# Transformer layer: block-scaled 16-head attention, then a top-two expert feed-forward network

A Trainium2 kernel in Tile, and a series of changes to it. Each change is traced through the code, then its result is given.

The main loop runs once per head and 128-row query tile, then twice more to drain. TensorE writes scores into `s` pairs, VectorE takes maxima, ScalarE exponentiates, and the probabilities, split into fp16 high and low parts, are transposed by DMAs on `nc.sync` into `PT` and `PTL`. `pv_unit` multiplies them with `V` some iterations later, while `fill` projects queries, keys and values for coming tiles and heads; finished heads go to `ot_d`, except the last, which stays on chip in `O15`. A second loop over 4 blocks and 11 chunks runs the experts, with output projection, layer norms and routing of later blocks placed between chunks. Tile derives the semaphores from reads and writes, engine streams follow the code under `tc.manual_schedule()`, and most large SBUF tiles share tag `x` of `kqv` (`NX` slots) while PSUM has three `s` pairs and one `pj` and one `pv` bank.

## The inputs

The reference program's inputs, by name, type and shape:

~~~text
L0_attn_x: float32 [1, 2048, 256]
L0_attn_wq_codes: float32 [256, 2048]
L0_attn_wq_scales: float32 [8, 2048]
L0_attn_bq: float32 [2048]
L0_attn_wk_codes: float32 [256, 2048]
L0_attn_wk_scales: float32 [8, 2048]
L0_attn_bk: float32 [2048]
L0_attn_wv_codes: float32 [256, 2048]
L0_attn_wv_scales: float32 [8, 2048]
L0_attn_bv: float32 [2048]
L0_attn_wo_codes: float32 [2048, 256]
L0_attn_wo_scales: float32 [64, 256]
L0_attn_bo: float32 [256]
L0_ffn_Wr: float32 [256, 8]
L0_ffn_Wg: float32 [8, 256, 176]
L0_ffn_Wu: float32 [8, 256, 176]
L0_ffn_Wd: float32 [8, 176, 256]
~~~

## The kernel

This version passes the check below.

~~~python
from contextlib import ExitStack
import concourse.bass as bass
import concourse.tile as tile
from concourse import bass_isa, mybir
from concourse.masks import make_identity
from concourse._compat import with_exitstack
F32 = mybir.dt.float32
F32R = mybir.dt.float32r
BF = mybir.dt.bfloat16
HP = mybir.dt.float16
I32 = mybir.dt.int32
U32 = mybir.dt.uint32
AF = mybir.ActivationFunctionType
ALU = mybir.AluOpType
AX = mybir.AxisListType
PSUM = bass.MemoryType.PSUM
DRAM = bass.MemoryType.DRAM
S = 2048
D = 256
NH = 16
F = NH * 128
NT = S // 128
E = 8
I = 176
EI = E * I
NCH = EI // 128
EPS = 1e-5
ISQ = 1.0 / 128.0 ** 0.5
XS = 1024.0
PS = 16384.0
NX = 22
@with_exitstack
def sandwich(
    ctx: ExitStack,
    tc: tile.TileContext,
    x: bass.AP,
    wq_codes: bass.AP,
    wq_scales: bass.AP,
    bq: bass.AP,
    wk_codes: bass.AP,
    wk_scales: bass.AP,
    bk: bass.AP,
    wv_codes: bass.AP,
    wv_scales: bass.AP,
    bv: bass.AP,
    wo_codes: bass.AP,
    wo_scales: bass.AP,
    bo: bass.AP,
    wr: bass.AP,
    wg: bass.AP,
    wu: bass.AP,
    wd: bass.AP,
    sel8: bass.AP,
    out: bass.AP,
):
    nc = tc.nc
    const = ctx.enter_context(tc.tile_pool(name="const", bufs=1))
    dram = ctx.enter_context(tc.tile_pool(name="dram", bufs=1, space=DRAM))
    ot_d = [dram.tile([128, 2, NH - 1, 2, 256], HP, name=f"ot_d{b}") for b in range(4)]
    nhalf = const.tile([128, 4], F32)
    nc.gpsimd.memset(nhalf, -0.5)
    bT = const.tile([128, 3, NH], F32)
    bqs = const.tile([128, 2, NH], F32)
    sig = const.tile([128, 4, 3], F32)
    ssc = const.tile([128, 2], F32)
    sgv = const.tile([128, 1], F32)
    def rstd_of(mv, n, pool):
        v = pool.tile([128, n], F32, name="ln_v")
        nc.vector.tensor_scalar(v, mv[:, :, 1], EPS, None, ALU.add)
        r = pool.tile([128, n], F32, name="ln_r")
        nc.gpsimd.tensor_tensor(r, v, nhalf[:, :n], ALU.pow)
        return r
    manual = ctx.enter_context(tc.manual_schedule())
    ident = const.tile([128, 128], F32)
    iota8 = const.tile([128, 8], F32)
    one3 = const.tile([3, 128], F32)
    bvT = bT[:, 2]
    bv3 = const.tile([128, NH, 3], BF)
    rst = const.tile([128, 2, E], F32)
    rw = const.tile([128, 2, 2, E], F32R)
    res = const.tile([128, 2, NH], F32)
    def tail_consts(i):
        if i == 0:
            nc.sync.dma_start(out=rst, in_=wr.rearrange("(kc p) e -> p kc e", p=128))
            nc.gpsimd.iota(iota8, [[1, 8]], base=0, channel_multiplier=0,
                           allow_small_or_imprecise_dtypes=True)
        else:
            nc.gpsimd.tensor_copy(bv3[:, :, 0], bvT)
            nc.gpsimd.tensor_tensor(res[:, 0], bvT, bv3[:, :, 0], ALU.subtract)
            nc.gpsimd.tensor_copy(bv3[:, :, 1], res[:, 0])
            nc.gpsimd.tensor_tensor(res[:, 1], res[:, 0], bv3[:, :, 1], ALU.subtract)
            nc.gpsimd.tensor_copy(bv3[:, :, 2], res[:, 1])
            nc.gpsimd.tensor_copy(rw[:, 0], rst)
            nc.gpsimd.tensor_tensor(rw[:, 1], rst, rw[:, 0].bitcast(F32), ALU.subtract)
    small = ctx.enter_context(tc.tile_pool(name="small", bufs=4))
    proj_ctx = ExitStack()
    xpool = proj_ctx.enter_context(tc.tile_pool(name="xT", bufs=1, side="right"))
    xnT = xpool.tile([128, NT, 4, 128], HP)
    wpool = proj_ctx.enter_context(tc.tile_pool(name="w", bufs=2, side="right"))
    stage = proj_ctx.enter_context(tc.tile_pool(name="stage", bufs=1, side="right"))
    W = {}
    raw = {}
    def load_w(p, which, piece):
        codes, scales = {
            "q": (wq_codes, wq_scales),
            "k": (wk_codes, wk_scales),
            "v": (wv_codes, wv_scales),
        }[which]
        cols = bass.ts(p, 256)
        if piece == 0:
            raw[(p, which)] = (
                stage.tile([128, 2, 256], F32, name="st_s"),
                stage.tile([128, 2, 256], F32, name="st_c"),
            )
        sc, cd = raw[(p, which)]
        if piece < 4:
            sv = scales.rearrange("(kc b) n -> b kc n", b=4)
            nc.gpsimd.dma_start(
                out=sc[32 * piece : 32 * piece + 32],
                in_=sv[piece : piece + 1, :, cols].to_broadcast([32, 2, 256]),
            )
        else:
            kc = piece - 4
            nc.gpsimd.dma_start(out=cd[:, kc], in_=codes[bass.ts(kc, 128), cols])
    def weight_steps(h, t):
        if h % 2 == 1:
            v_at, p = 3, (h + 3) // 2
        else:
            v_at, p = None, h // 2 + 1
        if p >= NH // 2:
            return
        if h == 0:
            plan = {
                1: ("v", (0, 1, 2)), 2: ("v", (3, 4, 5)), 14: ("q", (0, 1, 2)),
                15: ("q", (3, 4, 5)),
            }
            plan.update({6 + i: ("k", (i,)) for i in range(6)})
            done = {5: "v", 13: "k"}
        elif v_at is None:
            plan = {i: ("k", (i,)) for i in range(6)}
            plan.update({8 + i: ("q", (i,)) for i in range(6)})
            done = {7: "k", 15: "q"}
        else:
            plan = {v_at + i: ("v", (i,)) for i in range(6)}
            done = {v_at + 7: "v"}
        if h == 1 and t == 1:
            dequant(1, "q")
        if t in plan:
            which, pieces = plan[t]
            for i in pieces:
                load_w(p, which, i)
        if t in done:
            dequant(p, done[t])
    IX = {"q": 0, "k": 1, "v": 2}
    def scale_s(which):
        f = sig[:, 2, IX[which] : IX[which] + 1]
        ps, sc, cd = raw[(0, which)]
        nc.scalar.activation(sc, ps, AF.Copy, scale=f)
        raw[(0, which)] = (sc, cd)
    def dequant(p, which):
        sc, cd = raw.pop((p, which))
        f = sig[:, 2, IX[which] : IX[which] + 1]
        if p > 0:
            nc.gpsimd.tensor_scalar(sc, sc, f, 1.0, ALU.mult, ALU.mult)
        w = wpool.tile([128, 2, 256], BF, name="w" + which)
        nc.gpsimd.tensor_tensor(w, cd, sc, ALU.mult)
        W[(p, which)] = w
    psA = ctx.enter_context(tc.tile_pool(name="psA", bufs=1, space=PSUM))
    psS = ctx.enter_context(tc.tile_pool(name="psS", bufs=3, space=PSUM))
    def s_pair():
        return psS.tile([128, 2, 512], F32, name="s", tag="s", bufs=3)
    kqv = ctx.enter_context(tc.tile_pool(name="kqv", bufs=2))
    soft_ctx, pt_ctx = ExitStack(), ExitStack()
    K = {}
    Q = {}
    V = {}
    pending = []
    def flush():
        while pending:
            pending.pop(0)()
    def proj_psum(tag):
        if tag == "s":
            return s_pair()[:, 0]
        return psA.tile([128, 512], F32, name="pj", tag=tag)
    KP = {}
    def kq_tile(which, h, b):
        if which == "q":
            return kqv.tile([128, 2, 512], HP, name="qT", bufs=3)
        if b % 2 == 0:
            KP[h] = kqv.tile([128, 2, 2, 512], HP, name="kT", tag="x", bufs=NX)
        return KP[h][:, b % 2]
    def proj_qk(which, h, b, tag="pj", wide=None):
        w = W[(h // 2, which)]
        bias = bqs[:, IX[which], h : h + 1]
        ps = proj_psum(tag)
        col = bass.ts(h % 2, 128)
        n = 0
        for kc in range(2):
            for hl in range(2):
                nc.tensor.matmul(
                    ps, w[:, kc, col], xnT[:, 4 * b : 4 * b + 4, hl * 2 + kc, :],
                    start=(n == 0), stop=(n == 3),
                )
                n += 1
        t = kq_tile(which, h, b)
        if wide is None:
            nc.scalar.activation(t[:, 0, :], ps, AF.Identity, bias=bias)
            pending.append(lambda: nc.vector.scalar_tensor_tensor(
                t[:, 1, :], ps, bias, t[:, 0, :], ALU.add, ALU.subtract
            ))
        else:
            t32 = wide.tile([128, 512], F32, name="t32")
            nc.scalar.activation(t32, ps, AF.Identity, bias=bias)
            nc.gpsimd.tensor_copy(t[:, 0, :], t32)
            nc.gpsimd.tensor_tensor(t[:, 1, :], t32, t[:, 0, :], ALU.subtract)
        (Q if which == "q" else K)[(h, b)] = t
    def proj_v(p, t0, n, tag="pj", wide=None):
        w = W[(p, "v")]
        ps = proj_psum(tag)
        for j in range(n):
            i = 0
            for kc in range(2):
                for hl in range(2):
                    nc.tensor.matmul(
                        ps[:, bass.ts(j, 256)], xnT[:, t0 + j, hl * 2 + kc, :],
                        w[:, kc, :], start=(i == 0), stop=(i == 3),
                    )
                    i += 1
        if t0 % 4 == 0:
            V[(p, t0 // 4)] = kqv.tile([128, 2, 4, 256], HP, name="v", tag="x", bufs=NX)
        v = V[(p, t0 // 4)]
        sl = slice(t0 % 4, t0 % 4 + n)
        psv = ps[:, : n * 256].rearrange("p (t d) -> p t d", d=256)
        if wide is None:
            nc.scalar.copy(v[:, 0, sl, :], psv)
            pending.append(lambda: nc.vector.tensor_tensor(
                v[:, 1, sl, :], psv, v[:, 0, sl, :], ALU.subtract
            ))
        else:
            t32 = wide.tile([128, 512], F32, name="t32")[:, : n * 256].rearrange(
                "p (t d) -> p t d", d=256
            )
            nc.scalar.copy(t32, psv)
            nc.gpsimd.tensor_copy(v[:, 0, sl, :], t32)
            nc.gpsimd.tensor_tensor(v[:, 1, sl, :], t32, v[:, 0, sl, :], ALU.subtract)
    wo = []
    wo_raw = {}
    so = wo_scales.rearrange("(h b) n -> b h n", b=4)
    co = wo_codes.rearrange("(h p) n -> p h n", p=128)
    with tc.tile_pool(name="start", bufs=4) as st:
        xv = x.rearrange("b (c p t) d -> p (b c) t d", p=128, t=4)
        xts = [st.tile([128, 4, D], F32, name="xt") for c in range(4)]
        s8 = st.tile([8, 2, 128], F32, bufs=1)
        smax = st.tile([128, 3, 128], F32, bufs=1)
        b48 = st.tile([48, 128], F32, bufs=1)
        sc8 = st.tile([8, 3, 256], F32, bufs=1)
        nc.scalar.dma_start(out=s8, in_=sel8)
        for c in range(4):
            nc.sync.dma_start(out=xts[c], in_=xv[:, c])
        for i, scales in enumerate((wq_scales, wk_scales, wv_scales)):
            nc.scalar.dma_start(
                out=smax[:, i], in_=scales.rearrange("b (c n) -> (b c) n", n=128)
            )
        for i, bias in enumerate((bq, bk, bv)):
            nc.scalar.dma_start(
                out=b48[16 * i : 16 * i + 16], in_=bias.rearrange("(h p) -> h p", p=128)
            )
        cds = {}
        for i, (which, codes, scales) in enumerate(
            (("k", wk_codes, wk_scales), ("q", wq_codes, wq_scales), ("v", wv_codes, wv_scales))
        ):
            nc.gpsimd.dma_start(out=sc8[:, i], in_=scales[:, 0:256])
            cd = st.tile([128, 2, 256], F32, name="cd0", bufs=3)
            nc.sync.dma_start(
                out=cd, in_=codes.rearrange("(kc p) n -> p kc n", p=128)[:, :, 0:256]
            )
            cds[which] = (i, cd)
        for q in range(4):
            hs = slice(4 * q, 4 * q + 4)
            wc = kqv.tile([128, 4, D], F32, name="woc", tag="x", bufs=NX)
            nc.sync.dma_start(out=wc, in_=co[:, hs])
            ws = kqv.tile([128, 4, D], F32, name="wos", tag="x", bufs=NX)
            for b in range(4):
                nc.sync.dma_start(
                    out=ws[32 * b : 32 * b + 32],
                    in_=so[b : b + 1, hs].to_broadcast([32, 4, D]),
                )
            wo_raw[q] = (ws, wc)
        nc.gpsimd.memset(one3, 1.0)
        make_identity(nc, ident)
        def scale_bcast(which, ps):
            i, cd = cds[which]
            for kc in range(2):
                nc.tensor.matmul(
                    ps[:, bass.ts(kc, 256)], s8[:, kc], sc8[:, i], start=True, stop=True
                )
            sc = st.tile([128, 2, 256], F32, name="sc0", bufs=3)
            raw[(0, which)] = (ps.rearrange("p (k n) -> p k n", k=2), sc, cd)
        sm = st.tile([128, 8], F32, bufs=1)
        t3 = st.tile([3, 6], F32, bufs=1)
        sgp = {}
        def sig_bias():
            ps = psA.tile([128, 512], F32, name="bps", tag="pj")
            nc.tensor.transpose(ps[:, :48], b48, ident[:48, :48])
            sgp["b"] = ps
        def sig_local():
            ps = sgp["b"][:, :48].rearrange("p (i h) -> p i h", i=3)
            nc.vector.tensor_reduce(
                sm[:, 3:5], ps[:, 0:2], AX.X, ALU.max, apply_absolute_value=True
            )
            nc.vector.scalar_tensor_tensor(
                sm[:, 0:2], sm[:, 3:5], 1.0 / XS, sm[:, 0:2], ALU.mult, ALU.max
            )
            nc.vector.tensor_copy(bT, ps)
        def sig_rows():
            ps = psA.tile([128, 512], F32, name="smt", tag="pj")
            nc.tensor.transpose(ps[:3, :128], sm[:, 0:3], ident)
            sgp["t"] = ps
        def sig_pow():
            nc.vector.tensor_reduce(t3[:, 0:1], sgp["t"][:3, :128], AX.X, ALU.max)
            nc.vector.tensor_scalar(t3[:, 1:2], t3[:, 0:1], 1e-30, None, ALU.max)
            nc.vector.tensor_scalar(
                t3.bitcast(I32)[:, 2:3], t3.bitcast(I32)[:, 1:2], 0x7F800000, None,
                ALU.bitwise_and,
            )
            nc.vector.tensor_scalar(t3[:, 3:6], ident[:3, :3], t3[:, 2:3], None, ALU.mult)
            ps = psA.tile([128, 512], F32, name="sgb", tag="pj")
            nc.tensor.matmul(ps[:, :3], one3, t3[:, 3:6], start=True, stop=True)
            sgp["s"] = ps
        def sig_all():
            nc.vector.tensor_scalar(sig[:, 0], sgp["s"][:, :3], 0.125, None, ALU.mult)
            nc.vector.reciprocal(sig[:, 1], sig[:, 0])
            nc.vector.tensor_scalar(sig[:, 2], sig[:, 1], 1.0 / XS, None, ALU.mult)
        def sig_rest():
            for i in range(2):
                nc.vector.tensor_scalar(
                    bqs[:, i], bT[:, i], sig[:, 1, i : i + 1], None, ALU.mult
                )
            nc.vector.scalar_tensor_tensor(
                ssc[:, 0:1], sig[:, 0, 0:1], ISQ, sig[:, 0, 1:2], ALU.mult, ALU.mult
            )
            nc.vector.tensor_scalar(ssc[:, 1:2], ssc[:, 0:1], -1.0, None, ALU.mult)
        mvs, rs, nbs, xns, xps = {}, {}, {}, {}, {}
        def ln0_stats(c, between=None):
            mvs[c] = st.tile([128, 4, 2], F32, name="mv")
            bs = st.tile([128, 4, 6], F32, name="bs")
            for t in range(4):
                nc.vector.bn_stats(bs[:, t], xts[c][:, t, :])
            if between is not None:
                between()
            for t in range(4):
                nc.vector.bn_aggr(mvs[c][:, t, :], bs[:, t])
            v = st.tile([128, 4], F32, name="v0")
            nc.vector.tensor_scalar(
                v, mvs[c][:, :, 1], EPS, 1.0 / (XS * XS), ALU.add, ALU.mult
            )
            rs[c] = st.tile([128, 4], F32, name="r0")
            nc.gpsimd.tensor_tensor(rs[c], v, nhalf, ALU.pow)
        def ln0_nb(c):
            nbs[c] = st.tile([128, 4], F32, name="nb0")
            nc.vector.scalar_tensor_tensor(
                nbs[c], mvs[c][:, :, 0], -1.0, rs[c], ALU.mult, ALU.mult
            )
        def ln0_norm(c, eng):
            xns[c] = st.tile([128, 4, D], F32, name="xn", bufs=4)
            for t in range(4):
                r = rs[c][:, t : t + 1]
                if eng is nc.scalar:
                    nc.scalar.activation(
                        xns[c][:, t, :], xts[c][:, t, :], AF.Identity,
                        bias=nbs[c][:, t : t + 1], scale=r,
                    )
                else:
                    eng.tensor_scalar(
                        xns[c][:, t, :], xts[c][:, t, :], mvs[c][:, t, 0:1], r,
                        ALU.subtract, ALU.mult,
                    )
        def ln0_tr(c):
            xps[c] = s_pair()
            for t in range(4):
                for kc in range(2):
                    nc.tensor.transpose(
                        xps[c][:, kc, bass.ts(t, 128)], xns[c][:, t, bass.ts(kc, 128)], ident
                    )
        def xn_part(c, hl):
            return xnT[:, 4 * c : 4 * c + 4, 2 * hl : 2 * hl + 2, :].rearrange(
                "p t k q -> p k t q"
            )
        def ln0_high(c):
            nc.scalar.copy(
                xn_part(c, 0), xps[c].rearrange("p k (t q) -> p k t q", q=128)
            )
        def ln0_low(c):
            nc.vector.tensor_tensor(
                xn_part(c, 1), xps[c].rearrange("p k (t q) -> p k t q", q=128),
                xn_part(c, 0), ALU.subtract,
            )
        kq_ps = s_pair()
        scale_bcast("k", kq_ps[:, 0])
        scale_bcast("q", kq_ps[:, 1])
        sig_bias()
        ln0_stats(0)
        ln0_stats(1)
        nc.vector.tensor_reduce(sm[:, 0:3], smax, AX.X, ALU.max)
        sig_local()
        sig_rows()
        ln0_norm(0, nc.vector)
        ln0_tr(0)
        ln0_nb(1)
        sig_pow()
        ln0_norm(1, nc.scalar)
        ln0_tr(1)
        scale_bcast("v", psA.tile([128, 512], F32, name="scv", tag="pv"))
        ln0_stats(2)
        sig_all()
        ln0_high(0)
        scale_s("k")
        dequant(0, "k")
        ln0_low(0)
        sig_rest()
        ln0_stats(3, lambda: ln0_nb(2))
        ln0_high(1)
        scale_s("q")
        dequant(0, "q")
        ln0_norm(2, nc.scalar)
        ln0_low(1)
        ln0_tr(2)
        ln0_norm(3, nc.vector)
        ln0_high(2)
        proj_qk("k", 0, 0)
        flush()
        ln0_low(2)
        scale_s("v")
        ln0_tr(3)
        ln0_high(3)
        dequant(0, "v")
        proj_qk("q", 0, 0, "pv")
        flush()
        ln0_low(3)
        proj_qk("k", 0, 1, "s")
        flush()
        proj_qk("k", 0, 2)
        proj_qk("k", 0, 3, "pv")
        flush()
    pt = pt_ctx.enter_context(tc.tile_pool(name="pt", bufs=3, reuse_waits="tile"))
    soft = soft_ctx.enter_context(tc.tile_pool(name="soft", bufs=2, reuse_waits="tile"))
    PT, PTL = {}, {}
    def scores_half(h, t, half, m):
        q = Q[(h, t // 4)]
        qc = bass.ts(t % 4, 128)
        s = s_pair()
        for j in range(2):
            k = K[(h, 2 * half + j)]
            nc.tensor.matmul(s[:, j, :], q[:, 0, qc], k[:, 0, :], start=True, stop=False)
            nc.tensor.matmul(s[:, j, :], q[:, 0, qc], k[:, 1, :], start=False, stop=False)
        for j in range(2):
            k = K[(h, 2 * half + j)]
            nc.tensor.matmul(s[:, j, :], q[:, 1, qc], k[:, 0, :], start=False, stop=True)
        nc.vector.tensor_reduce(m[:, half : half + 1], s, AX.XY, ALU.max)
        return s
    def negmax(m):
        nc.vector.tensor_scalar(
            m[:, 2:3], m[:, 0:1], m[:, 1:2], ssc[:, 1:2], ALU.max, ALU.mult
        )
    def softmax(pair, m):
        p = soft.tile([128, S], F32, name="p")
        for i, s in enumerate(pair):
            nc.scalar.activation(
                p[:, bass.ts(i, 1024)], s,
                AF.Exp, bias=m[:, 2:3], scale=ssc[:, 0:1], accum_out=m[:, 3 + i : 4 + i],
            )
        return p
    def recip(m):
        nc.vector.tensor_scalar(
            m[:, 5:6], m[:, 3:4], m[:, 4:5], 1.0 / PS, ALU.add, ALU.mult
        )
        nc.vector.reciprocal(m[:, 6:7], m[:, 5:6])
    def high_part(h, t, m, p):
        ph = kqv.tile([128, S], HP, name="ph", tag="x", bufs=NX)
        nc.scalar.activation(ph, p, AF.Copy, scale=m[:, 6:7])
        if t % 2 == 0:
            PT[(h, t // 2)] = pt.tile([128, 2, 16, 128], HP, name="pth")
        nc.sync.dma_start_transpose(
            out=PT[(h, t // 2)][:, t % 2], in_=ph
        )
        return ph
    LOW = {}
    def low_half(half, h, t, m, p, ph):
        if half == 0:
            LOW[(h, t)] = kqv.tile([128, S], HP, name="pl", tag="x", bufs=NX)
        pl = LOW[(h, t)]
        cs = bass.ts(half, 1024)
        nc.vector.scalar_tensor_tensor(
            pl[:, cs], p[:, cs], m[:, 6:7], ph[:, cs], ALU.mult, ALU.subtract
        )
        if half == 1:
            if t % 2 == 0:
                PTL[(h, t // 2)] = pt.tile([128, 2, 16, 128], HP, name="ptl")
            nc.sync.dma_start_transpose(
                out=PTL[(h, t // 2)][:, t % 2], in_=LOW.pop((h, t))
            )
    pvps = {}
    O15 = {}
    def halves(t):
        return t.rearrange("p (f q) -> p f q", f=2)
    PV_ORDER = [(c, i) for c in range(16) for i in (0, 1)]
    PV_ORDER += [(c, 2) for c in range(16)]
    def pv_part(h, b, e):
        if e == 0:
            pvps[(h, b)] = psA.tile([128, 512], F32, name="pv")
        ps = pvps[(h, b)]
        dc = bass.ts(h % 2, 128)
        f = e // 4
        for n in range(12 * (e % 4), 12 * (e % 4) + 12):
            c, i = PV_ORDER[n]
            d = (PTL if i == 2 else PT)[(h, 2 * b + f)]
            nc.tensor.matmul(
                ps[:, bass.ts(f, 256)], V[(h // 2, c // 4)][:, i % 2, c % 4, dc],
                d[:, :, c, :], start=(n == 0), stop=(n == 47),
            )
        if e == 7:
            if h == NH - 1:
                o = kqv.tile([128, 2, 2, 256], HP, name="o_last", tag="x", bufs=NX)
                O15[b] = o
            else:
                o = soft.tile([128, 2, 2, 256], HP, name="o", bufs=1)
            if (h, b) == (NH - 1, 3):
                ps2 = halves(ps)
                nc.scalar.activation(o[:, :, 0, :], ps2, AF.Copy, scale=1.0 / PS)
                nc.vector.scalar_tensor_tensor(
                    o[:, :, 1, :], ps2, 1.0 / PS, o[:, :, 0, :], ALU.mult, ALU.subtract
                )
            else:
                t32 = soft.tile([128, 512], F32, name="t32")
                nc.scalar.activation(t32, ps, AF.Copy, scale=1.0 / PS)
                nc.gpsimd.tensor_copy(o[:, :, 0, :], halves(t32))
                nc.gpsimd.tensor_tensor(
                    o[:, :, 1, :], halves(t32), o[:, :, 0, :], ALU.subtract
                )
            if h < NH - 1:
                nc.gpsimd.dma_start(
                    out=ot_d[b][:, :, h].rearrange("p f l q -> p f (l q)"),
                    in_=o.rearrange("p f l q -> p f (l q)"),
                )
    QK = {0: ("q", 0, 1), 2: ("k", 1, 0), 4: ("q", 0, 2), 6: ("k", 1, 1),
          8: ("q", 0, 3), 10: ("k", 1, 2), 12: ("q", 1, 0), 14: ("k", 1, 3)}
    V0 = (6, 8, 12, 14)
    LASTQ = {0: 1, 1: 2, 4: 3}
    def fill(h, t):
        p = h // 2
        if h == 0 and t < 4:
            proj_v(0, V0[t], 2, "pv", wide=soft)
            if t == 1:
                proj_v(0, 10, 2, wide=soft)
        if h == NH - 1:
            if t in LASTQ:
                proj_qk("q", h, LASTQ[t], wide=soft)
        elif t in QK:
            kind, dh, b = QK[t]
            if h + dh < NH:
                proj_qk(kind, h + dh, b, wide=soft)
        elif h % 2 == 0:
            if t == 1 and h > 0:
                proj_v(p, 14, 1, wide=soft)
            elif t == 3 and h > 0:
                proj_v(p, 15, 1, wide=soft)
            elif t >= 5 and p + 1 < NH // 2:
                if h > 0 or t > 7:
                    proj_v(p + 1, (t - 5) // 2, 1, wide=soft)
                elif t == 7:
                    proj_v(p + 1, 0, 2, wide=soft)
        elif p + 1 < NH // 2:
            proj_v(p + 1, 6 + t // 2, 1, wide=soft)
    def pv_unit(u):
        n, e = divmod(u - PVLAG, 8)
        if 0 <= n < 4 * NH:
            pv_part(n // 4, n % 4, e)
    def dequant_wo(j):
        sc, cd = wo_raw[j // 2]
        if j % 4 == 0:
            wo.append(kqv.tile([128, 8, D], BF, name="wo", tag="x", bufs=NX))
        hs = slice(2 * (j % 4), 2 * (j % 4) + 2)
        rs = slice(2 * (j % 2), 2 * (j % 2) + 2)
        nc.gpsimd.tensor_tensor(wo[j // 4][:, hs], cd[:, rs], sc[:, rs], ALU.mult)
    def bias_row():
        pb = psA.tile([128, 512], F32, name="pb", tag="pj")
        for h in range(NH):
            nc.tensor.matmul(
                pb[:3, :D], bv3[:, h, :], wo[h // 8][:, h % 8, :],
                start=(h == 0), stop=(h == NH - 1),
            )
        b3 = small.tile([3, D], F32, name="b3", bufs=1)
        nc.scalar.copy(b3, pb[:3, :D])
        return b3
    def bias_row2(b3):
        pb2 = psA.tile([128, 512], F32, name="pb2", tag="pj")
        nc.tensor.matmul(pb2[:, :D], one3, b3, start=True, stop=True)
        nc.vector.tensor_copy(crow, pb2[:, :D])
    def split_piece(dst, stg, on_pool):
        nc.scalar.copy(dst[0], stg)
        eng = nc.gpsimd if on_pool else nc.vector
        eng.tensor_tensor(dst[1], stg, dst[0].bitcast(F32), ALU.subtract)
    gu_raw = {}
    def load_gu(src, i, pool, tag, bufs, eng=None):
        kc, eh = divmod(i, 2)
        stg = pool.tile([128, 4, I], F32, name="gu_raw", tag=tag, bufs=bufs)
        (eng or nc.sync).dma_start(
            out=stg,
            in_=src.rearrange("e (kc p) i -> kc p e i", p=128)[kc][:, 4 * eh : 4 * eh + 4],
        )
        return stg
    def split_gu(dst, i, stg, on_pool):
        kc, eh = divmod(i, 2)
        cs = slice(64 * eh, 64 * eh + 64)
        split_piece(
            (dst[:, 0, kc, :, cs], dst[:, 1, kc, :, cs]),
            stg.rearrange("p e i -> p (e i)").rearrange("p (r c) -> p c r", c=NCH), on_pool,
        )
    OIN = {}
    def load_oi(b, half, j, tag="x", eng=None):
        n = 4 if j < 3 else 3
        oi = kqv.tile([128, n, 2, 256], HP, name="oi", tag=tag, bufs=NX)
        (eng or nc.sync).dma_start(
            out=oi.rearrange("p h l q -> p (h l q)"),
            in_=ot_d[b][:, half, 4 * j : 4 * j + n].rearrange("p h l q -> p (h l q)"),
        )
        OIN[(b, half, j)] = [oi[:, hh] for hh in range(n)]
    PVLAG = 9
    NS = NH * NT
    prev = None
    gw, crow, brow = None, None, None
    gst = {}
    AT, MV, XT, CT = {}, {}, {}, {}
    OPS = {}
    def aux_psum(shape, dtype, name, tag):
        if tag == "s":
            return psS.tile(shape, dtype, name=name + "_s", tag="s", bufs=3)
        return psA.tile(shape, dtype, name=name, tag=tag)
    def op_mm(b, half, js, tag="pj", part=3):
        if js[0] == 0:
            if half == 0:
                AT[b] = kqv.tile([128, 4, D], F32, name="at", tag="x", bufs=NX)
                MV[b] = small.tile([128, 4, 2], F32, name="mv")
        first = (0, 3) if part == 2 else (0,)
        last = (part, 3)
        if js[0] in first:
            OPS[(b, half)] = aux_psum([128, 2, D], F32, "op", tag)
        ps = OPS[(b, half)]
        for j in js:
            oi = OIN.pop((b, half, j))
            if j == 3:
                oi.append(O15[b][:, half])
            for t in range(2):
                for hh in range(4):
                    for hl in range(2):
                        nc.tensor.matmul(
                            ps[:, t], oi[hh][:, hl, bass.ts(t, 128)],
                            wo[j // 2][:, 4 * (j % 2) + hh, :],
                            start=(j in first and t == 0 and hh == 0 and hl == 0),
                            stop=(j in last and t == 1 and hh == 3 and hl == 1),
                        )
        at = AT[b]
        tt = slice(2 * half, 2 * half + 2)
        cb = crow.unsqueeze(1).to_broadcast([128, 2, D])
        if js[-1] == 3:
            add = at[:, tt] if part == 2 else cb
            nc.vector.scalar_tensor_tensor(
                at[:, tt], ps, sig[:, 0, 2:3], add, ALU.mult, ALU.add,
            )
            stats(at, MV[b], 2 * half, 2 * half + 2)
        elif js[-1] == part:
            nc.scalar.activation(at[:, tt], ps, AF.Copy, scale=sig[:, 0, 2:3])
            nc.gpsimd.tensor_tensor(at[:, tt], at[:, tt], cb, ALU.add)
    def op_pass(b, half, tag="pj"):
        op_mm(b, half, (0, 1, 2, 3), tag)
    def stats(src, mv, t0, t1):
        bs = small.tile([128, 4, 6], F32, name="bs")
        for t in range(t0, t1):
            nc.vector.bn_stats(bs[:, t], src[:, t, :])
        for t in range(t0, t1):
            nc.vector.bn_aggr(mv[:, t, :], bs[:, t])
    def norm(dst, src, mv, r):
        for t in range(4):
            nc.vector.tensor_scalar(
                dst[:, t, :], src[:, t, :], mv[:, t, 0:1], r[:, t : t + 1],
                ALU.subtract, ALU.mult,
            )
    R1, R2, MV2 = {}, {}, {}
    def ln_a(b):
        R1[b] = rstd_of(MV[b], 4, small)
    def ln_b1(b):
        norm(AT[b], AT[b], MV[b], R1[b])
        nc.vector.tensor_tensor(X1[b], AT[b], X1[b], ALU.add)
    def ln_b2(b):
        MV2[b] = small.tile([128, 4, 2], F32, name="mv2")
        stats(X1[b], MV2[b], 0, 4)
        R2[b] = rstd_of(MV2[b], 4, small)
    def ln_c(b):
        norm(AT[b], X1[b], MV2[b], R2[b])
    X1 = {}
    XV = x.rearrange("b (c p t) d -> p (b c) t d", p=128, t=4)
    GW_LOAD = {1: 0, 3: 1, 5: 2, 7: 3}
    GW_SPLIT = {5: 0, 7: 1, 9: 2, 11: 3}
    OI_LOAD = {
        2: (0, 1, 0), 4: (0, 1, 1), 6: (0, 1, 2), 8: (0, 0, 3), 9: (0, 1, 3),
        10: (1, 0, 0), 11: (1, 0, 1), 12: (1, 0, 2), 13: (1, 0, 3),
    }
    OI_USE = {
        5: (0, 0, (0,)), 6: (0, 0, (1,)), 7: (0, 0, (2,)), 8: (0, 1, (0,)), 9: (0, 1, (1,)),
        10: (0, 1, (2,)), 11: (0, 0, (3,)),
        12: (1, 0, (0,)), 13: (1, 0, (1,)), 14: (1, 0, (2,)), 15: (1, 0, (3,)),
    }
    def early(t):
        nonlocal crow, brow
        if t == 7:
            crow = small.tile([128, D], F32, name="crow", bufs=1)
            brow = kqv.tile([128, D], F32, name="brow", tag="x", bufs=NX)
            nc.sync.dma_start(out=brow, in_=bo.partition_broadcast(128))
        if t == 9:
            gst["b3"] = bias_row()
        if t == 11:
            bias_row2(gst.pop("b3"))
        if t == 13:
            nc.gpsimd.tensor_tensor(crow, crow, brow, ALU.add)
        if t in (8, 10, 12):
            load_oi(0, 0, t // 2 - 4, eng=nc.scalar)
    def late(t):
        nonlocal gw
        if t == 5:
            proj_ctx.close()
            rp = ctx.enter_context(tc.tile_pool(name="gw", bufs=1, side="right"))
            gw = rp.tile([128, 2, 2, NCH, 128], F32R)
        if t in OI_USE:
            b = OI_USE[t][0]
            op_mm(*OI_USE[t], "pj", 2 if b == 0 else 3)
            if t == 11:
                op_mm(0, 1, (3,), "pj", 2)
        if t in GW_SPLIT:
            split_gu(gw, GW_SPLIT[t], gst.pop(GW_SPLIT[t]), True)
        if t in GW_LOAD:
            i = GW_LOAD[t]
            gst[i] = load_gu(wg, i, kqv, "x", NX, nc.scalar)
        if t in OI_LOAD:
            load_oi(*OI_LOAD[t], eng=nc.scalar)
        if t == 0:
            X1[0] = kqv.tile([128, 4, D], F32, name="x1_0", tag="x", bufs=NX)
            nc.scalar.dma_start(out=X1[0], in_=XV[:, 0])
        LN0 = {12: ln_a, 13: ln_b1, 14: ln_b2, 15: ln_c}
        if t in LN0:
            LN0[t](0)
    defer = False
    prev2 = None
    for g in range(NS + 2):
        h, t = divmod(g, NT)
        live = g < NS
        if live:
            m = small.tile([128, 8], F32, name="m", bufs=6)
            s0 = scores_half(h, t, 0, m)
            if g == 0:
                proj_v(0, 0, 2)
                proj_v(0, 2, 2, "pv")
                proj_v(0, 4, 2, "s", wide=soft)
        if prev is not None:
            recip(prev[2])
        if prev2 is not None:
            low_half(1, *prev2)
        flush()
        if defer:
            pv_unit(2 * g - 1)
            defer = False
        pv_unit(2 * g)
        if prev is not None:
            prev = (*prev, high_part(*prev))
        if live:
            s1 = scores_half(h, t, 1, m)
            negmax(m)
            p = softmax((s0, s1), m)
        if prev is not None:
            low_half(0, *prev)
        prev2 = prev
        first = live and (2 * g + 1 - PVLAG) % 8 == 0
        if not first:
            pv_unit(2 * g + 1)
        if live:
            fill(h, t)
        if first and h == NH - 1:
            defer = True
        elif first:
            pv_unit(2 * g + 1)
        if live:
            prev = (h, t, m, p)
        else:
            prev = None
        if live:
            weight_steps(h, t)
        if h == 0 and t in (8, 9):
            tail_consts(t - 8)
        if 7 <= g < 15:
            dequant_wo(g - 7)
        if h == NH - 2:
            early(t)
        if h == NH - 1:
            late(t)
        if g == NS:
            ust = [load_gu(wu, i, kqv, "x", NX) for i in range(4)]
            for j in range(4):
                load_oi(1, 1, j)
    UEND = 2 * (NS + 2)
    def tr(b, kc, tag="pj"):
        xn = AT[b]
        if kc == 0 and b == 0:
            XT[b] = [
                kqv.tile([128, 2, 512], F32R, name="xT0", tag="x", bufs=NX)
                for _ in range(2)
            ]
        elif kc == 0:
            xt = tl.tile([128, 2, 2, 512], F32R, name="xT", bufs=2)
            XT[b] = [xt[:, 0], xt[:, 1]]
        xh, xl = XT[b]
        ps = aux_psum([128, 512], F32, "trp", tag)
        for t in range(4):
            nc.tensor.transpose(ps[:, bass.ts(t, 128)], xn[:, t, bass.ts(kc, 128)], ident)
        nc.scalar.copy(xh[:, kc], ps)
        nc.vector.tensor_tensor(xl[:, kc], ps, xh[:, kc].bitcast(F32), ALU.subtract)
    LGT, LG, CW = {}, {}, {}
    def router_a(b, tag="pj"):
        xT = XT[b]
        ps = aux_psum([8, 512], F32, "rp", tag)
        n = 0
        for kc in range(2):
            for a, w in ((0, 0), (1, 0), (0, 1)):
                nc.tensor.matmul(
                    ps, rw[:, w, kc, :], xT[a][:, kc, :], start=(n == 0), stop=(n == 5)
                )
                n += 1
        if b == 0:
            LGT[b] = kqv.tile([8, 512], F32, name="lgT0", tag="x", bufs=NX)
        else:
            LGT[b] = tl.tile([8, 512], F32, name="lgT", tag="sg", bufs=3)
        nc.scalar.copy(LGT[b], ps)
    def router_b(b, tag="pj"):
        ps = aux_psum([128, 4, 8], F32, "lgp", tag)
        for t in range(4):
            nc.tensor.transpose(ps[:, t], LGT[b][:, bass.ts(t, 128)], ident[:8, :8])
        lg = small.tile([128, 4, 8], F32, name="lg", bufs=1)
        nc.vector.tensor_copy(lg, ps)
        mx = small.tile([128, 4, 8], F32, name="mx", bufs=1)
        ix = small.tile([128, 4, 8], U32, name="ix", bufs=1)
        for t in range(4):
            nc.vector.max(mx[:, t, :], lg[:, t, :])
        for t in range(4):
            nc.vector.max_index(ix[:, t, :], mx[:, t, :], lg[:, t, :])
        d12 = small.tile([128, 4, 2], F32, name="d12", bufs=1)
        nc.vector.tensor_tensor(d12[:, :, 0], mx[:, :, 0], mx[:, :, 1], ALU.subtract)
        nc.vector.tensor_tensor(d12[:, :, 1], mx[:, :, 1], mx[:, :, 0], ALU.subtract)
        w12 = small.tile([128, 4, 2], F32, name="w12", bufs=1)
        nc.scalar.activation(w12, d12, AF.Sigmoid)
        ixf = small.tile([128, 4, 2], F32, name="ixf", bufs=1)
        nc.vector.tensor_copy(ixf, ix[:, :, 0:2])
        LG[b] = (ixf, w12)
    def router_c(b):
        ixf, w12 = LG.pop(b)
        cw = small.tile([128, 2, 4, 8], F32, name="cw", bufs=1)
        sh = [128, 2, 4, 8]
        io = iota8.unsqueeze(1).unsqueeze(1).to_broadcast(sh)
        nc.vector.tensor_tensor(
            cw, io, ixf.rearrange("p t j -> p j t").unsqueeze(3).to_broadcast(sh),
            ALU.is_equal,
        )
        nc.vector.tensor_tensor(
            cw, cw, w12.rearrange("p t j -> p j t").unsqueeze(3).to_broadcast(sh), ALU.mult
        )
        cx = tl.tile([128, 4, 8, 16], F32, name="cx", tag="sg", bufs=3)
        sx = [128, 4, 8, 16]
        nc.vector.tensor_tensor(
            cx, cw[:, 0].unsqueeze(3).to_broadcast(sx), cw[:, 1].unsqueeze(3).to_broadcast(sx),
            ALU.add,
        )
        CW[b] = cx
    CU = {}
    def router_d(b, tag="pj"):
        cx = CW.pop(b)
        pc = aux_psum([128, 512], F32, "pct", tag)
        for t in range(4):
            nc.tensor.transpose(
                pc[:, bass.ts(t, 128)], cx[:, t].rearrange("p e r -> p (e r)"), ident
            )
        CU[b] = tl.tile([128, 512], F32, name="cu", bufs=2)
        nc.scalar.copy(CU[b], pc)
    HS, DPS = {}, {}
    def gate_up(b, c):
        xT = XT[b]
        ps = psS.tile([128, 2, 512], F32, name="gup", tag="s", bufs=3)
        for i, w in enumerate((gw, uw)):
            n = 0
            for kc in range(2):
                for a, wl in ((0, 0), (1, 0), (0, 1)):
                    nc.tensor.matmul(
                        ps[:, i], w[:, wl, kc, c], xT[a][:, kc, :],
                        start=(n == 0), stop=(n == 5),
                    )
                    n += 1
        sg = tl.tile([128, 512], F32, name="sg", bufs=3)
        cu = CU[b]
        cg = tl.tile([128, 512], F32, name="cg", bufs=2)
        hh = tl.tile([128, 2, 512], F32R, name="hh", bufs=3)
        ends = b == 3 and c >= NCH - 2
        parts = 2 if b == 3 and c == NCH - 1 else 1
        def low(f):
            fs = bass.ts(f, 512 // parts)
            nc.scalar.copy(hh[:, 0, fs], sg[:, fs])
            (nc.vector if ends else nc.gpsimd).tensor_tensor(
                hh[:, 1, fs], sg[:, fs], hh[:, 0, fs].bitcast(F32), ALU.subtract
            )
        for f in range(parts):
            fs = bass.ts(f, 512 // parts)
            nc.scalar.activation(sg[:, fs], ps[:, 0, fs], AF.Sigmoid)
            nc.vector.tensor_tensor(sg[:, fs], sg[:, fs], ps[:, 0, fs], ALU.mult)
            nc.vector.tensor_tensor(cg[:, fs], cu[:, fs], ps[:, 1, fs], ALU.mult)
            if f > 0:
                low(f - 1)
            nc.vector.tensor_tensor(sg[:, fs], sg[:, fs], cg[:, fs], ALU.mult)
        low(parts - 1)
        HS[(b, c)] = hh
    def down(b, c):
        hh = HS.pop((b, c))
        if c == 0:
            two = psS.tile([128, 4, D], F32, name="dps", tag="s", bufs=3)
            one = psA.tile([128, 2, D], F32, name="dpa", tag="pj") if b == 3 else two
            DPS[b] = (one, two)
        for t in range(4):
            dps = DPS[b][t // 2]
            tc_ = bass.ts(t, 128)
            for i, (a, w) in enumerate(((0, 0), (0, 1), (1, 0))):
                nc.tensor.matmul(
                    dps[:, t, :], hh[:, a, tc_], dw[:, w, c],
                    start=(c == 0 and t % 2 == 0 and i == 0),
                    stop=(c == NCH - 1 and t % 2 == 1 and i == 2),
                )
    YT = {}
    def fin0(b):
        y = kqv.tile([128, 4, D], F32, name="y", tag="x", bufs=NX)
        nc.scalar.copy(y, DPS.pop(b)[1])
        YT[b] = y
    MV3, R3 = {}, {}
    def fin1(b):
        MV3[b] = small.tile([128, 4, 2], F32, name="mv3")
        stats(YT[b], MV3[b], 0, 4)
        R3[b] = rstd_of(MV3[b], 4, small)
    def fin2(b):
        y = YT[b]
        norm(y, y, MV3[b], R3[b])
        nc.vector.tensor_tensor(y, y, X1[b], ALU.add)
        nc.sync.dma_start(
            out=OV[:, b], in_=y
        )
    def loads(b, n=8):
        for i in range(n):
            load_oi(b, i // 4, i % 4)
    def fin_last(b):
        y = kqv.tile([128, 4, D], F32, name="y", tag="x", bufs=NX)
        mv = small.tile([128, 4, 2], F32, name="mv3")
        r = []
        for half, dps in enumerate(DPS[b]):
            t0 = 2 * half
            stats(dps, mv, t0, t0 + 2)
            r.append(rstd_of(mv[:, t0 : t0 + 2], 2, small))
        nb = small.tile([128, 2], F32, name="nb", bufs=1)
        for t in range(2):
            nc.vector.tensor_scalar(
                y[:, t, :], DPS[b][0][:, t, :], mv[:, t, 0:1], r[0][:, t : t + 1],
                ALU.subtract, ALU.mult,
            )
        nc.vector.scalar_tensor_tensor(
            nb, mv[:, 2:4, 0], -1.0, r[1], ALU.mult, ALU.mult
        )
        for t in range(2):
            nc.scalar.activation(
                y[:, 2 + t, :], DPS[b][1][:, 2 + t, :], AF.Identity,
                bias=nb[:, t : t + 1], scale=r[1][:, t : t + 1],
            )
        for half in range(2):
            ts_ = slice(2 * half, 2 * half + 2)
            nc.vector.tensor_tensor(y[:, ts_], y[:, ts_], X1[b][:, ts_], ALU.add)
            nc.sync.dma_start(out=OV[:, b, ts_], in_=y[:, ts_])
    OV = out.rearrange("b (c p t) d -> p (b c) t d", p=128, t=4)
    dsrc = wd.rearrange("e i d -> (e i) d").rearrange("(p c) d -> p c d", c=NCH)
    def load_d(c0):
        stg = kqv.tile([128, 4, D], F32, name="draw", tag="x", bufs=NX)
        c1 = min(c0 + 4, NCH)
        nc.sync.dma_start(out=stg[:, : c1 - c0], in_=dsrc[:, c0:c1])
        return stg, c0, c1
    def split_d(stg, c0, c1):
        split_piece((dw[:, 0, c0:c1], dw[:, 1, c0:c1]), stg[:, : c1 - c0], True)
    def load_x1(b):
        if b == 1:
            X1[b] = kqv.tile([128, 4, D], F32, name="x1_1", tag="x", bufs=NX)
        else:
            X1[b] = kqv.tile([128, 4, D], F32, name=f"x1_{b}", tag="x", bufs=NX)
        nc.sync.dma_start(out=X1[b], in_=XV[:, b])
    pv_unit(UEND)
    soft_ctx.close()
    nc.scalar.activation(sgv, ssc[:, 0:1], AF.Sigmoid)
    uwp = ctx.enter_context(tc.tile_pool(name="uw", bufs=1, side="right", reuse_waits="tile"))
    uw = uwp.tile([128, 2, 2, NCH, 128], F32R)
    d0 = load_d(0)
    d1 = load_d(4)
    split_gu(uw, 0, ust[0], True)
    tr(0, 0, "s")
    pv_unit(UEND + 1)
    split_gu(uw, 1, ust[1], False)
    tr(0, 1, "s")
    pv_unit(UEND + 2)
    split_gu(uw, 2, ust[2], True)
    router_a(0, "s")
    pv_unit(UEND + 3)
    split_gu(uw, 3, ust[3], False)
    router_b(0, "s")
    pv_unit(UEND + 4)
    pt_ctx.close()
    tl = ctx.enter_context(tc.tile_pool(name="tl", bufs=1, reuse_waits="tile"))
    dw = tl.tile([128, 2, NCH, D], F32R)
    router_c(0)
    split_d(*d0)
    load_x1(1)
    loads(2, 4)
    op_mm(1, 1, (0, 1), "s")
    router_d(0, "s")
    split_d(*d1)
    op_mm(1, 1, (2, 3), "s")
    ln_a(1)
    d2 = load_d(8)
    for j in range(4):
        load_oi(2, 1, j)
    PREP = {
        0: [ln_c],
        1: [lambda b: tr(b, 0)],
        2: [lambda b: tr(b, 1)],
        3: [router_a],
        4: [router_b],
        5: [router_c],
        6: [router_d],
    }
    PREP2 = {
        5: [lambda b: op_pass(b, 0)],
        7: [lambda b: op_pass(b, 1)],
        8: [ln_a],
        9: [ln_b1],
        10: [ln_b2],
    }
    FIRST = {
        0: [lambda: ln_b1(1)],
        1: [lambda: ln_b2(1)],
        2: [lambda: ln_c(1), lambda: split_d(*d2), lambda: load_x1(2)],
        3: [lambda: op_pass(2, 0, "pv")],
        5: [lambda: tr(1, 0), lambda: op_pass(2, 1, "pv"), lambda: loads(3, 7)],
        6: [lambda: tr(1, 1)],
        7: [lambda: router_a(1)],
        8: [lambda: router_b(1), lambda: router_c(1), lambda: ln_a(2)],
        9: [lambda: router_d(1), lambda: ln_b1(2)],
        10: [lambda: ln_b2(2)],
    }
    FIN = {2: fin1, 3: fin2}
    for q in range(4 * NCH + 2):
        b, c = divmod(q, NCH)
        if b < 4:
            gate_up(b, c)
        if q >= 2:
            pb, pc_ = divmod(q - 2, NCH)
            down(pb, pc_)
            if pc_ == NCH - 1 and pb < 3:
                fin0(pb)
        if b == 0:
            for f in FIRST.get(c, []):
                f()
        elif b < 3:
            for f in PREP.get(c, []):
                f(b + 1)
        if b == 1:
            for f in PREP2.get(c, []):
                f(b + 2)
        if 0 < b < 4 and c in FIN:
            FIN[c](b - 1)
        if (b, c) == (1, 3):
            load_oi(3, 1, 3)
            load_x1(3)
    fin_last(3)
_INS = [
    "L0_attn_x", "L0_attn_wq_codes", "L0_attn_wq_scales", "L0_attn_bq",
    "L0_attn_wk_codes", "L0_attn_wk_scales", "L0_attn_bk",
    "L0_attn_wv_codes", "L0_attn_wv_scales", "L0_attn_bv",
    "L0_attn_wo_codes", "L0_attn_wo_scales", "L0_attn_bo",
    "L0_ffn_Wr", "L0_ffn_Wg", "L0_ffn_Wu", "L0_ffn_Wd",
]
def kernel(**inputs):
    import numpy as np
    import concourse.bacc as bacc
    from concourse.bass_utils import run_bass_kernel_spmd
    nc = bacc.Bacc("TRN2", target_bir_lowering=False, num_devices=1)
    arrays, args = {}, []
    def add(name, a):
        a = np.ascontiguousarray(a)
        arrays[name] = a
        args.append(
            nc.dram_tensor(name, a.shape, mybir.dt.from_np(a.dtype), kind="ExternalInput").ap()
        )
    for name in _INS:
        add(f"in_{name}", inputs[name])
    sel8 = np.zeros((8, 2, 128), np.float32)
    for kc in range(2):
        for p in range(128):
            sel8[4 * kc + p // 32, kc, p] = 1.0
    add("const_sel8", sel8)
    args.append(nc.dram_tensor("out_0", (1, S, D), F32, kind="ExternalOutput").ap())
    with tile.TileContext(nc) as tc:
        sandwich(tc, *args)
    r = run_bass_kernel_spmd(nc, [arrays], core_ids=[0])
    return r.results[0]["out_0"]
~~~

## The check

Each version is built for the chip and then run in the instruction-level simulator with its race detector on. The run must end, and the outputs must be finite and agree with the reference within bounds. A version can fail by a data race (a PSUM bank conflict among them), a semaphore race, a deadlock, NaN or inf, wrong values, a read of memory that it has not written, or a refusal by the build. The simulator fills memory that was never written with NaN and refuses most reads of bytes that still belong to an earlier tile. Tile gives a tile its slot at its first write; tiles of one tag take their slots in the order in which the code first writes them, while other ready work may be reordered; a deadlock over slots is found when the kernel is built.

## Change 1, to the kernel above

~~~diff
--- before.py
+++ after.py
@@ -544,14 +544,11 @@
                 )
     QK = {0: ("q", 0, 1), 2: ("k", 1, 0), 4: ("q", 0, 2), 6: ("k", 1, 1),
           8: ("q", 0, 3), 10: ("k", 1, 2), 12: ("q", 1, 0), 14: ("k", 1, 3)}
-    V0 = (6, 8, 12, 14)
     LASTQ = {0: 1, 1: 2, 4: 3}
     def fill(h, t):
         p = h // 2
-        if h == 0 and t < 4:
-            proj_v(0, V0[t], 2, "pv", wide=soft)
-            if t == 1:
-                proj_v(0, 10, 2, wide=soft)
+        if h == 0 and t < 5:
+            proj_v(0, 6 + 2 * t, 2, "pv", wide=soft)
         if h == NH - 1:
             if t in LASTQ:
                 proj_qk("q", h, LASTQ[t], wide=soft)
@@ -706,8 +703,8 @@
         10: (1, 0, 0), 11: (1, 0, 1), 12: (1, 0, 2), 13: (1, 0, 3),
     }
     OI_USE = {
-        5: (0, 0, (0,)), 6: (0, 0, (1,)), 7: (0, 0, (2,)), 8: (0, 1, (0,)), 9: (0, 1, (1,)),
-        10: (0, 1, (2,)), 11: (0, 0, (3,)),
+        3: (0, 0, (0,)), 5: (0, 0, (1,)), 6: (0, 0, (2,)), 7: (0, 1, (0,)), 8: (0, 1, (1,)),
+        9: (0, 1, (2,)), 10: (0, 0, (3,)), 11: (0, 1, (3,)),
         12: (1, 0, (0,)), 13: (1, 0, (1,)), 14: (1, 0, (2,)), 15: (1, 0, (3,)),
     }
     def early(t):
@@ -733,8 +730,6 @@
         if t in OI_USE:
             b = OI_USE[t][0]
             op_mm(*OI_USE[t], "pj", 2 if b == 0 else 3)
-            if t == 11:
-                op_mm(0, 1, (3,), "pj", 2)
         if t in GW_SPLIT:
             split_gu(gw, GW_SPLIT[t], gst.pop(GW_SPLIT[t]), True)
         if t in GW_LOAD:
@@ -1005,6 +1000,7 @@
     uw = uwp.tile([128, 2, 2, NCH, 128], F32R)
     d0 = load_d(0)
     d1 = load_d(4)
+    loads(2)
     split_gu(uw, 0, ust[0], True)
     tr(0, 0, "s")
     pv_unit(UEND + 1)
@@ -1023,7 +1019,6 @@
     router_c(0)
     split_d(*d0)
     load_x1(1)
-    loads(2, 4)
     op_mm(1, 1, (0, 1), "s")
     router_d(0, "s")
     split_d(*d1)
~~~

It spreads pair 0's `proj_v` calls, starts block 0's `op_mm` steps at `t == 3`, and issues `loads(2)` before `tr(0, 0, "s")`, keeping the later `load_oi(2, 1, j)` loop. Two things are to be checked: whether tag `x` can seat all these `oi` tiles in write order, and whether the single `pj` buffer is free whenever `proj_qk` and `OPS[(0, 0)]` need it.

After `d1`, tag `x` has 21 live tiles. `split_gu(uw, 0, ...)` and the `tr` transposes free `ust[0]` and `AT[0]`, so three early `oi` fit. `OIN[(2, 0, 3)]` must wait, since its three siblings are read only in `FIRST[3]`. `XT[0]` is written after it, and every other holder waits for a reader that stands or waits behind `XT[0]`. Tag `x` cannot seat them. That fault lies after the main loop.

`OI_USE[3]` calls `op_mm(0, 0, (0,), "pj", 2)` in head 15 and opens `OPS[(0, 0)]` in the only `pj` buffer. With `part == 2`, the first read of that tile is `nc.scalar.activation(at[:, tt], ps, ...)` after the step for `j == 2`, now at `t == 6`. At `t == 4`, `fill` finds `LASTQ[4]` and calls `proj_qk("q", h, 3, wide=soft)`, whose default tag is `pj`.

Its first matmul waits for `op` to be released. The release needs the `op_mm` matmuls of `t == 5` and `t == 6`, which stand behind that matmul in TensorE's stream. The circle closes at `g == 244`, ahead of the code that holds the other fault.

Verdict: it deadlocks.

Result: the version deadlocked.

~~~text
DeadlockException: Deadlock detected!
Tile pj_16775 (needed by I-16776, InstMatmult from kernel.py::200) is waiting for a slot of tag 'pj' (without tag= or offset=, a tile's tag is its name) of pool 'psA' (bufs=1); all of that tag's slots are held by op_16707.
If the tiles on a line above must be live at the same time, raise bufs= for their tag or give some of them another tag.
  line 1110, in kernel: with tile.TileContext(nc) as tc:
~~~

## Change 2, to the kernel above

~~~diff
--- before.py
+++ after.py
@@ -28,7 +28,7 @@
 ISQ = 1.0 / 128.0 ** 0.5
 XS = 1024.0
 PS = 16384.0
-NX = 22
+NX = 21
 @with_exitstack
 def sandwich(
     ctx: ExitStack,
@@ -56,7 +56,7 @@
     nc = tc.nc
     const = ctx.enter_context(tc.tile_pool(name="const", bufs=1))
     dram = ctx.enter_context(tc.tile_pool(name="dram", bufs=1, space=DRAM))
-    ot_d = [dram.tile([128, 2, NH - 1, 2, 256], HP, name=f"ot_d{b}") for b in range(4)]
+    ot_d = [dram.tile([128, 2, NH, 2, 256], HP, name=f"ot_d{b}") for b in range(4)]
     nhalf = const.tile([128, 4], F32)
     nc.gpsimd.memset(nhalf, -0.5)
     bT = const.tile([128, 3, NH], F32)
@@ -442,7 +442,7 @@
         proj_qk("k", 0, 2)
         proj_qk("k", 0, 3, "pv")
         flush()
-    pt = pt_ctx.enter_context(tc.tile_pool(name="pt", bufs=3, reuse_waits="tile"))
+    pt = pt_ctx.enter_context(tc.tile_pool(name="pt", bufs=2, reuse_waits="tile"))
     soft = soft_ctx.enter_context(tc.tile_pool(name="soft", bufs=2, reuse_waits="tile"))
     PT, PTL = {}, {}
     def scores_half(h, t, half, m):
@@ -544,14 +544,11 @@
                 )
     QK = {0: ("q", 0, 1), 2: ("k", 1, 0), 4: ("q", 0, 2), 6: ("k", 1, 1),
           8: ("q", 0, 3), 10: ("k", 1, 2), 12: ("q", 1, 0), 14: ("k", 1, 3)}
-    V0 = (6, 8, 12, 14)
     LASTQ = {0: 1, 1: 2, 4: 3}
     def fill(h, t):
         p = h // 2
-        if h == 0 and t < 4:
-            proj_v(0, V0[t], 2, "pv", wide=soft)
-            if t == 1:
-                proj_v(0, 10, 2, wide=soft)
+        if h == 0 and t < 5:
+            proj_v(0, 6 + 2 * t, 2, "pv", wide=soft)
         if h == NH - 1:
             if t in LASTQ:
                 proj_qk("q", h, LASTQ[t], wide=soft)
~~~

It lowers `NX` to 21 and the `pt` pool to two buffers, widens `ot_d` to `NH` heads, and spreads pair 0's `proj_v` calls over `t` 0 to 4. Two things are to be checked: whether `pv_part` finishes with each `PT` and `PTL` tile without waiting on the transpose that reuses its slot, and whether 21 slots of tag `x` suffice in write order.

For block `n = 4 * h + b`, `pv_part` last reads the first pair's `PT` at `e == 2`, the second unit of `g = 4n + 5`, and its `PTL` at `e == 3`, the first unit of `4n + 6`. With two buffers, the transposes that reuse those slots are issued in the same iterations, just ahead of these units. They wait on `nc.sync`. The units read `PTL` data whose transposes were issued by `4n + 3`, earlier on that queue. The second pair repeats this two iterations later. TensorE needs nothing from a waiting transpose.

At `g == NS` tag `x` holds two `wo`, four `V`, `X1[0]`, `AT[0]`, `AT[1]`, `O15[1]`, `O15[2]`, the last `ph` and `pl`, four `ust` and four `oi`: 21. `low_half(1, ...)` frees `ph` and `pl`, and `d0` and `d1` restore 21. The first `XT[0]` tile takes the slot of `ust[0]`. The second takes that of `AT[0]`, freed by the transposes of `tr(0, 1, "s")`, which need only an `s` buffer. Two more `ust` leave before `lgT0`. The main loop needs at most 21 at once, in `g == 7`: eight `wo_raw` tiles, `wo[0]`, three `kT`, five `v`, two `ph` and two `pl`. All 21 slots suffice.

Verdict: it passes the check.

Result: the version passed the check.

## Change 3, on top of change 2

~~~diff
--- before.py
+++ after.py
@@ -28,7 +28,7 @@
 ISQ = 1.0 / 128.0 ** 0.5
 XS = 1024.0
 PS = 16384.0
-NX = 21
+NX = 22
 @with_exitstack
 def sandwich(
     ctx: ExitStack,
@@ -56,7 +56,7 @@
     nc = tc.nc
     const = ctx.enter_context(tc.tile_pool(name="const", bufs=1))
     dram = ctx.enter_context(tc.tile_pool(name="dram", bufs=1, space=DRAM))
-    ot_d = [dram.tile([128, 2, NH, 2, 256], HP, name=f"ot_d{b}") for b in range(4)]
+    ot_d = [dram.tile([128, 2, NH - 1, 2, 256], HP, name=f"ot_d{b}") for b in range(4)]
     nhalf = const.tile([128, 4], F32)
     nc.gpsimd.memset(nhalf, -0.5)
     bT = const.tile([128, 3, NH], F32)
@@ -442,7 +442,7 @@
         proj_qk("k", 0, 2)
         proj_qk("k", 0, 3, "pv")
         flush()
-    pt = pt_ctx.enter_context(tc.tile_pool(name="pt", bufs=2, reuse_waits="tile"))
+    pt = pt_ctx.enter_context(tc.tile_pool(name="pt", bufs=3, reuse_waits="tile"))
     soft = soft_ctx.enter_context(tc.tile_pool(name="soft", bufs=2, reuse_waits="tile"))
     PT, PTL = {}, {}
     def scores_half(h, t, half, m):
~~~

It restores `NX` to 22, `ot_d` to `NH - 1` heads and `pt` to three buffers, keeping pair 0's `proj_v` calls spread over `t` 0 to 4. Two things are to be checked: whether the enlarged `kqv` and `pt` pools fit in SBUF beside the other open pools, and whether every `ot_d` access stays within the first fifteen heads.

The 22 slots of tag `x` are 4 KiB each and the three `qT` tiles 2 KiB, so `kqv` takes 94 KiB per partition. `pth` and `ptl` are 8 KiB, three of each: 48 KiB. `soft` takes 22 KiB, and `xT`, `w` and `stage` on the right 26 KiB, 190 KiB together. `const` and `small`, with tiles padded to 32 bytes, add 1,952 and 4,032 bytes. When `uw` opens, `soft` and the projection pools are closed and `pt` remains: 94 + 48 + 22 + 22 = 186 KiB.

The tightest point is `tl`, opened after `pt_ctx.close()`: `dw` 22, `xT` 16, `hh` 12, `sg` 6, `cu` 4 and `cg` 4 make 64 KiB. With `kqv`, `gw` and `uw` that is 202 KiB, and with the two small pools about 207.8, inside the 208 KiB that the Trainium skill's SBUF page gives.

The write to `ot_d[b][:, :, h]` stands under `if h < NH - 1`, so `h` ends at 14. `load_oi` reads heads `4 * j` to `4 * j + n - 1`, with `n = 3` at `j == 3`: 14 again. Head 15 comes from `O15`, so fifteen heads are enough.

Verdict: it passes the check.

Result: the version passed the check.

## Change 4, to the kernel above

~~~diff
--- before.py
+++ after.py
@@ -28,7 +28,7 @@
 ISQ = 1.0 / 128.0 ** 0.5
 XS = 1024.0
 PS = 16384.0
-NX = 22
+NX = 21
 @with_exitstack
 def sandwich(
     ctx: ExitStack,
@@ -56,7 +56,7 @@
     nc = tc.nc
     const = ctx.enter_context(tc.tile_pool(name="const", bufs=1))
     dram = ctx.enter_context(tc.tile_pool(name="dram", bufs=1, space=DRAM))
-    ot_d = [dram.tile([128, 2, NH - 1, 2, 256], HP, name=f"ot_d{b}") for b in range(4)]
+    ot_d = [dram.tile([128, 2, NH, 2, 256], HP, name=f"ot_d{b}") for b in range(4)]
     nhalf = const.tile([128, 4], F32)
     nc.gpsimd.memset(nhalf, -0.5)
     bT = const.tile([128, 3, NH], F32)
@@ -704,6 +704,7 @@
     OI_LOAD = {
         2: (0, 1, 0), 4: (0, 1, 1), 6: (0, 1, 2), 8: (0, 0, 3), 9: (0, 1, 3),
         10: (1, 0, 0), 11: (1, 0, 1), 12: (1, 0, 2), 13: (1, 0, 3),
+        14: (1, 1, 0), 15: (1, 1, 1),
     }
     OI_USE = {
         5: (0, 0, (0,)), 6: (0, 0, (1,)), 7: (0, 0, (2,)), 8: (0, 1, (0,)), 9: (0, 1, (1,)),
@@ -742,6 +743,9 @@
             gst[i] = load_gu(wg, i, kqv, "x", NX, nc.scalar)
         if t in OI_LOAD:
             load_oi(*OI_LOAD[t], eng=nc.scalar)
+        if t == 15:
+            load_oi(1, 1, 2, eng=nc.scalar)
+            load_oi(1, 1, 3, eng=nc.scalar)
         if t == 0:
             X1[0] = kqv.tile([128, 4, D], F32, name="x1_0", tag="x", bufs=NX)
             nc.scalar.dma_start(out=X1[0], in_=XV[:, 0])
@@ -779,6 +783,8 @@
             low_half(0, *prev)
         prev2 = prev
         first = live and (2 * g + 1 - PVLAG) % 8 == 0
+        if g >= NS:
+            op_mm(1, 1, ((0, 1), (2, 3))[g - NS], "s")
         if not first:
             pv_unit(2 * g + 1)
         if live:
@@ -803,8 +809,9 @@
             late(t)
         if g == NS:
             ust = [load_gu(wu, i, kqv, "x", NX) for i in range(4)]
+        if g == NS + 1:
             for j in range(4):
-                load_oi(1, 1, j)
+                load_oi(2, 0, j)
     UEND = 2 * (NS + 2)
     def tr(b, kc, tag="pj"):
         xn = AT[b]
@@ -870,7 +877,10 @@
         nc.vector.tensor_tensor(
             cw, cw, w12.rearrange("p t j -> p j t").unsqueeze(3).to_broadcast(sh), ALU.mult
         )
-        cx = tl.tile([128, 4, 8, 16], F32, name="cx", tag="sg", bufs=3)
+        if b == 0:
+            cx = kqv.tile([128, 4, 8, 16], F32, name="cx0", tag="x", bufs=NX)
+        else:
+            cx = tl.tile([128, 4, 8, 16], F32, name="cx", tag="sg", bufs=3)
         sx = [128, 4, 8, 16]
         nc.vector.tensor_tensor(
             cx, cw[:, 0].unsqueeze(3).to_broadcast(sx), cw[:, 1].unsqueeze(3).to_broadcast(sx),
@@ -1007,31 +1017,31 @@
     d1 = load_d(4)
     split_gu(uw, 0, ust[0], True)
     tr(0, 0, "s")
+    tr(0, 1, "s")
     pv_unit(UEND + 1)
     split_gu(uw, 1, ust[1], False)
-    tr(0, 1, "s")
+    op_mm(2, 0, (0, 1), "s")
+    router_a(0, "s")
+    split_gu(uw, 2, ust[2], True)
     pv_unit(UEND + 2)
-    split_gu(uw, 2, ust[2], True)
-    router_a(0, "s")
-    pv_unit(UEND + 3)
     split_gu(uw, 3, ust[3], False)
     router_b(0, "s")
+    op_mm(2, 0, (2, 3), "s")
+    for j in range(4):
+        load_oi(2, 1, j)
+    pv_unit(UEND + 3)
+    router_c(0)
     pv_unit(UEND + 4)
     pt_ctx.close()
     tl = ctx.enter_context(tc.tile_pool(name="tl", bufs=1, reuse_waits="tile"))
     dw = tl.tile([128, 2, NCH, D], F32R)
-    router_c(0)
     split_d(*d0)
     load_x1(1)
-    loads(2, 4)
-    op_mm(1, 1, (0, 1), "s")
     router_d(0, "s")
     split_d(*d1)
-    op_mm(1, 1, (2, 3), "s")
+    op_mm(2, 1, (0, 1, 2, 3), "s")
     ln_a(1)
     d2 = load_d(8)
-    for j in range(4):
-        load_oi(2, 1, j)
     PREP = {
         0: [ln_c],
         1: [lambda b: tr(b, 0)],
@@ -1052,8 +1062,7 @@
         0: [lambda: ln_b1(1)],
         1: [lambda: ln_b2(1)],
         2: [lambda: ln_c(1), lambda: split_d(*d2), lambda: load_x1(2)],
-        3: [lambda: op_pass(2, 0, "pv")],
-        5: [lambda: tr(1, 0), lambda: op_pass(2, 1, "pv"), lambda: loads(3, 7)],
+        5: [lambda: tr(1, 0), lambda: loads(3, 7)],
         6: [lambda: tr(1, 1)],
         7: [lambda: router_a(1)],
         8: [lambda: router_b(1), lambda: router_c(1), lambda: ln_a(2)],
~~~

It lowers `NX` to 21, widens `ot_d`, moves block 1's and block 2's `op_mm` work and loads earlier, and puts block 0's `cx` in `kqv`. Two things are to be checked: whether tag `x` can seat `oi`, `cx0` and `O15[3]` in write order before `V` is released, and whether three `s` buffers suffice while `OPS[(2, 0)]` stays open across `router_a` and `router_b`.

By the end of `g == NS + 1`, both `op_mm(1, 1, ...)` steps have freed four `oi` and `O15[1]`. With `OIN[(2, 0, j)]`, `d0` and `d1` loaded and `ust[0]` split, tag `x` holds two `wo`, four `V`, `X1[0]`, `AT[0]`, `AT[1]`, `O15[2]`, three `ust`, four `oi` and two `draw`: 19. `XT[0]` makes 21. `tr(0, 1, "s")` then frees `AT[0]`, three splits free `ust`, `op_mm(2, 0, ...)` frees four `oi`, `lgT0` comes and goes, and `AT[2]` enters: 14. `OIN[(2, 1, j)]` brings 18, `cx0` 19 and `O15[3]` 20, all four `V` still counted. The main loop needs at most 21 at once, in `g == 7`: eight `wo_raw` tiles, `wo[0]`, three `kT`, five `v`, two `ph` and two `pl`.

The `s` tiles are first written in the order `OPS[(1, 1)]`, two `trp`, `OPS[(2, 0)]`, `rp`, `lgp`. The output add of `op_mm(1, 1, (2, 3), "s")` frees the slot that `OPS[(2, 0)]` takes. `rp` takes the first `trp` slot, freed by the writes into `XT[0]` that `router_a` reads anyway. The second `trp` is freed the same way for `lgp`. Neither router step needs `OPS[(2, 0)]` to close, so three buffers suffice.

Verdict: it passes the check.

Result: the version passed the check.

## Change 5, to the kernel above

~~~diff
--- before.py
+++ after.py
@@ -1023,15 +1023,12 @@
     router_c(0)
     split_d(*d0)
     load_x1(1)
-    loads(2, 4)
     op_mm(1, 1, (0, 1), "s")
     router_d(0, "s")
     split_d(*d1)
     op_mm(1, 1, (2, 3), "s")
     ln_a(1)
     d2 = load_d(8)
-    for j in range(4):
-        load_oi(2, 1, j)
     PREP = {
         0: [ln_c],
         1: [lambda b: tr(b, 0)],
@@ -1061,6 +1058,7 @@
         10: [lambda: ln_b2(2)],
     }
     FIN = {2: fin1, 3: fin2}
+    loads(2)
     for q in range(4 * NCH + 2):
         b, c = divmod(q, NCH)
         if b < 4:
~~~

It removes the two separate groups of block 2 `oi` loads and issues all eight through one `loads(2)` just before the main `q` loop. Two things are to be checked: whether every `OIN[(2, half, j)]` entry exists before the `op_pass` that pops it, and whether tag `x` can seat the eight tiles after `X1[1]` and `d2` and still serve `X1[2]` and `AT[2]`.

`loads(2)` uses its default `n=8`, so `load_oi(b, i // 4, i % 4)` binds `OIN[(2, 0, 0)]` to `OIN[(2, 1, 3)]` before `q == 0`. `op_pass(2, 0, "pv")` pops the first four in `FIRST[3]` and `op_pass(2, 1, "pv")` the others in `FIRST[5]`, with `O15[2]` for head 15. Each entry is loaded once and popped once.

Ahead of the loads in the code, `pv_unit(UEND + 4)` has made the last reads of `V`, both `op_mm(1, 1, ...)` steps have read their `oi` and `O15[1]`, and `d0` and `d1` are split. Tag `x` then holds two `wo`, `X1[0]`, `X1[1]`, `AT[1]`, `O15[2]`, `O15[3]`, two `XT[0]` tiles and `d2`: 10. The eight loads make 18 of 22, and none of those earlier releases depends on them.

`split_d(*d2)` frees one slot and `X1[2]` takes one: 18. `AT[2]` is first written after the matmuls of `op_pass(2, 0, "pv")`, with four `oi` gone: 15. The second `op_pass` frees four more and `O15[2]`, leaving 10, and `loads(3, 7)` brings 17. Every first write finds a slot.

Verdict: it passes the check.

Result: the version passed the check.
